# A change to a kernel

A Trainium2 kernel in raw Bass. Each change is traced through the code before it is run; then its result is given, and at the end why.

## The inputs

From the reference program:

~~~python
kernel_name = 'mk_gnn_ffn_d1_gnn_r8_44c12b'
~~~

The reference program's inputs, by name, type and shape:

~~~text
x: float32 [6250, 256]
src: int32 [106250]
dst: int32 [106250]
edge_type_400: int32 [106250]
L0_gnn_rel1: float32 [400, 256]
L0_gnn_W_in1: float32 [256, 256]
L0_gnn_W_out1: float32 [256, 256]
L0_gnn_W_loop1: float32 [256, 256]
L0_gnn_b1: float32 [256]
L0_gnn_rel2: float32 [400, 256]
L0_gnn_W_in2: float32 [256, 256]
L0_gnn_W_out2: float32 [256, 256]
L0_gnn_W_loop2: float32 [256, 256]
L0_gnn_b2: float32 [256]
L0_gnn_res: float32 [1]
L0_gnn_mu_w: float32 [256, 256]
L0_gnn_mu_b: float32 [256]
L0_ffn_Wr: float32 [256, 8]
L0_ffn_br: float32 [8]
L0_ffn_W1: float32 [8, 256, 512]
L0_ffn_b1: float32 [8, 512]
L0_ffn_W2: float32 [8, 512, 256]
L0_ffn_b2: float32 [8, 256]
L0_ffn_gamma: float32 [256]
L0_ffn_beta: float32 [256]
~~~

## The kernel

This version passes the check below. Parts that the changes do not touch are left out, as marked.

~~~python
from contextlib import ExitStack
import concourse.bass as bass
from concourse import mybir
ALU = mybir.AluOpType
# ... lines 5 to 11 stand in the diff
ds = bass.ds
P = 128
NODES, DIM = 6250, 256
DC = DIM // P
CHUNK = 2 * P
CHUNKS = -(-NODES // CHUNK)
NODES_PAD = CHUNKS * CHUNK
EDGES = 106250
HALF = EDGES // 2
GROUP = 4
RING = 16
GROUPS_IN_RING = RING // GROUP
TILES_HALF = -(-HALF // (P * RING)) * RING
TILES = 2 * TILES_HALF
GROUPS = TILES // GROUP
STEPS = TILES // RING
WIN = 64
HOT_ACT = 2
WINDOWS = -(-NODES // WIN)
ACC_W = NODES_PAD
# ... lines 32 to 40 stand in the diff
assert 0 < REST and 2 * REST <= P
HID = 512
HC = HID // P
EXPERTS = 8
# ... lines 45 to 49 left out
def wait_past(eng, sem, value):
    if not isinstance(value, int) or value > 0:
        eng.wait_ge(sem, value)
def wait_apart(eng, sem, value, passed):
    if not isinstance(value, int) or value > 0:
        eng.wait_ge(sem, value)
        eng.sem_inc(passed, 1)
# ... lines 57 to 74 left out
class Scope:
# ... lines 76 to 82 left out
    def sb(self, name, shape, dt=F32):
        return self.ctx.enter_context(self.nc.sbuf_tensor(f"{self.name}_{name}", shape, dt))
    def ps(self, name, shape, dt=F32):
        return self.ctx.enter_context(self.nc.psum_tensor(f"{self.name}_{name}", shape, dt))
    def sem(self, name):
        self.sems.append(self.nc.alloc_semaphore(f"{self.name}_{name}"))
        return self.sems[-1]
def rows_of(dram, c):
    return dram[ds(c * CHUNK, CHUNK), :].rearrange("(j p) d -> p j d", p=P)
def product(pe, out, a, b, first=True, last=True):
# ... lines 93 to 105 stand in the diff
        gmin = group_max[:, 0]
        gmax = group_max[:, 1]
        half_at = s.sb("half_at", [P, GROUPS])
        acc_at = s.sb("acc_at", [P, GROUPS])
        span = s.sb("span", [P, GROUPS])
# ... lines 111 to 115 left out
        mv = s.sb("mv", [P, BUFS, 2, 2])
        rstd = s.sb("rstd", [P, BUFS, 2])
# ... lines 118 to 125 stand in the diff
        zeroed = s.sem("zeroed")
        chain = s.sem("chain")
# ... lines 128 to 136 left out
        passed = s.sem("passed")
        block = ctx.enter_context(nc.Block())
# ... lines 139 to 145 stand in the diff
                wait_past(sp, emb_done, c + 1 - BUFS)
                sp.dma_start(x_rows[:, b], rows_of(x, c)).then_inc(x_in[b], 16)
            def store(c, b, n):
                sp.wait_ge(emb_done, c + 1)
                sp.dma_start(rows_of(emb, c), e_rows[:, b]).then_inc(stored[b], 16)
                sp.wait_ge(copied, c + 1)
                sp.dma_start(emb_t[ds(c, 1)].rearrange("o p f -> p (o f)"),
                             e_t[:, b].rearrange("p k n -> p (k n)")).then_inc(stored[b], 16)
# ... lines 154 to 160 stand in the diff
        def _(pool):
            pool.memset(K["ident"][:], 0.0).then_inc(consts, 1)
            pool.memset(K["ones_r"][:].bitcast(F32), 1.0).then_inc(consts, 1)
            pool.iota(K["type_of"][:], [[P, RCHUNKS]], base=0, channel_multiplier=1,
                      allow_small_or_imprecise_dtypes=True).then_inc(consts, 1)
            pool.memset(K["minus_half"][:], -0.5).then_inc(consts, 1)
            pool.memset(K["eps"][:], EPS).then_inc(consts, 1)
            pool.memset(K["zeros"][:], 0.0).then_inc(consts, 1)
            pool.iota(K["node_iota"][:], [[1, WIN]], base=0, channel_multiplier=0,
                      allow_small_or_imprecise_dtypes=True).then_inc(consts, 1)
            pool.iota(half_at[:], [[ACC_W, 2], [0, GROUPS // 2]], base=0, channel_multiplier=0,
                      allow_small_or_imprecise_dtypes=True).then_inc(consts, 1)
# ... lines 173 to 179 stand in the diff
            def inverse_deviation(c, b, n):
                pool.wait_ge(mv_done, 2 * c + 2)
                wait_past(pool, emb_done, c + 1 - BUFS)
                pool.tensor_tensor(rstd[:, b], mv[:, b, :, 1], K["eps"][:], ALU.add).then_inc(rstd_done, 1)
                pool.wait_ge(rstd_done, 2 * c + 1)
                pool.tensor_tensor(rstd[:, b], rstd[:, b], K["minus_half"][:, 0:2], ALU.pow).then_inc(rstd_done, 1)
            over_chunks(pool, (0, inverse_deviation), ring=BUFS)
        @block.vector
        def _(dve):
# ... lines 189 to 200 stand in the diff
            def moments(c, b, n):
                dve.wait_ge(x_in[b], 16 * (n + 1))
# ... lines 203 to 205 left out
                for j in range(2):
                    wait_apart(dve, stats_done, 2 * c + 1 + j, passed)
                    dve.bn_aggr(mv[:, b, j], stats[:, b, j]).then_inc(mv_done, 1)
            def normalize(c, b, n):
# ... lines 210 to 212 left out
                for j in range(2):
                    ins = dve.tensor_scalar(e_rows[:, b, j], x_rows[:, b, j], mv[:, b, j, 0:1],
                                            rstd[:, b, j:j + 1], ALU.subtract, ALU.mult)
                ins.then_inc(emb_done, 1)
            over_chunks(dve, (0, moments), (1, normalize), ring=BUFS)
            dve.wait_ge(reduced, 1)
            dve.wait_ge(consts, 9)
            dve.tensor_tensor(span[:], gmax, gmin, ALU.add).then_inc(chain, 1)
# ... lines 221 to 227 stand in the diff
            dve.tensor_copy(K["acc_at"][:], acc_at[:]).then_inc(chain, 1)
            dve.tensor_reduce(span_max[:], span[:], AX_X, ALU.max).then_inc(chain, 1)
            dve.wait_ge(chain, 12)
            dve.tensor_copy(K["span"][:], span_max[:]).then_inc(chain, 1)
            dve.tensor_scalar(K["type_of"][32:64, FULL:], K["type_of"][32:64, FULL:], -32.0, None,
# ... lines 233 to 238 stand in the diff
            def transpose(c, b, n):
                pe.wait_ge(emb_done, c + 1)
                wait_past(pe, copied, c + 1 - BUFS)
                for k in range(DC):
                    for j in range(2):
                        ins = pe.transpose(tr[b][:, k, j * P:(j + 1) * P],
                                           e_rows[:, b, j, k * P:(k + 1) * P], K["ident"][:])
                ins.then_inc(tr_done, 1)
            over_chunks(pe, (0, transpose), ring=BUFS)
        @block.scalar
        def _(act):
            def copy(c, b, n):
                act.wait_ge(tr_done, c + 1)
                wait_past(act, stored[b], 32 * n)
                act.copy(e_t[:, b], tr[b][:]).then_inc(copied, 1)
            def clear(c, b, n):
# ... lines 255 to 263 stand in the diff
    def turn(i, q):
        for lag, stage in stages:
            step = i + (q - lag) // GROUPS_IN_RING
            g = GROUPS_IN_RING * i + q - lag
            if not isinstance(g, int) or 0 <= g < GROUPS:
                stage(g, (q - lag) % GROUPS_IN_RING, step)
    apart = 2 if rolled else STEPS
    for i in range(apart):
        for q in range(GROUPS_IN_RING):
            turn(i, q)
    if rolled:
        with eng.Fori(apart, STEPS) as i:
            for q in range(GROUPS_IN_RING):
# ... lines 277 to 289 stand in the diff
        m_hi = s.sb("m_hi", [P, 2, GROUP, DIM + 2], F32R)
        m_lo = s.sb("m_lo", [P, 2, GROUP, DIM], F32R)
        sel = s.sb("sel", [P, GROUPS_IN_RING, (GROUP + 1) * WIN], F32R)
        sums_sb = s.sb("sums_sb", [WIN, 2, DIM + 2])
# ... lines 294 to 305 stand in the diff
        hot_act = s.sem("hot_act")
        rel_done = s.sem("rel_done")
        selected = s.sem("selected")
        messages = s.sem("messages")
        hi_done = s.sem("hi_done")
        lo_done = s.sem("lo_done")
        filled = s.sem("filled")
        summed = s.sem("summed")
        sums_copied = s.sem("sums_copied")
        turned = s.sem("turned")
        acc_added = s.sem("acc_added")
        deg_added = s.sem("deg_added")
        win_step = s.sem("win_step")
        win_selected = s.sem("win_selected")
        win_summed = s.sem("win_summed")
        win_added = s.sem("win_added")
# ... lines 322 to 344 stand in the diff
                                            bass.IndirectOffsetOnAxis(ap=at, axis=0)).then_inc(gathered[q], 16)
            over_groups(pool, (0, gather))
        @block.scalar
        def _(act):
            act.dma_start(rel_sb[:, 0:FULL, :], rel[0:FULL * P, :].rearrange("(c p) d -> p c d", p=P))\
               .then_inc(rel_in, 16)
            act.wait_ge(rel_zero, 1)
            for at in (0, 32):
                act.dma_start(rel_sb[at:at + REST, FULL, :], rel[FULL * P:RELS, :]).then_inc(rel_in, 16)
# ... lines 354 to 366 stand in the diff
                                         bias=1.0, scale=-1.0)
                ins.then_inc(hot_act, 1)
            def copy_sums(g, q, i):
                act.wait_ge(summed, g + 1)
                wait_past(act, turned, g - 1)
# ... lines 372 to 380 stand in the diff
            dve.memset(sel[:].bitcast(F32), 0.0).then_inc(filled, 1)
            dve.memset(m_hi[:, :, :, DIM:].bitcast(F32), 0.0).then_inc(filled, 1)
            dve.wait_ge(filled, 2)
            dve.memset(m_hi[:, :, :, DIM:DIM + 1].bitcast(F32), 1.0).then_inc(filled, 1)
# ... lines 385 to 387 left out
            dve.tensor_tensor(rel_lo[:], rel_sb[:, 0:FULL, :], rel_hi[:, 0:FULL, :].bitcast(F32),
                              ALU.subtract).then_inc(rel_split, 1)
# ... lines 390 to 411 stand in the diff
                                         dst.unsqueeze(2).to_broadcast([P, GROUP, WIN]), ALU.is_equal)
            def add(b, base, acc_at, added, counted):
                part = K["acc"][:, ds(acc_at, WIN), :]
                dve.tensor_tensor(part, part, sums_t[b][:, 0:DC, :].rearrange("p k n -> p n k"),
                                  ALU.add).then_inc(added, 1)
                if first:
                    part = K["deg"][:, ds(base, WIN)]
                    dve.tensor_tensor(part, part, sums_t[b][:, DC, :], ALU.add).then_inc(counted, 1)
            def short():
                def one_window(g, q, i):
                    wait_past(dve, summed, g + 1 - GROUPS_IN_RING)
# ... lines 423 to 440 stand in the diff
                    with dve.Fori(0, WINDOWS) as w:
                        dve.wait_ge(win_step, g * (2 * WINDOWS + 1) + 2 * w + 1)
                        dve.tensor_scalar(win_base[:], win_base[:], float(WIN), None, ALU.add).then_inc(win_step, 1)
                        dve.wait_ge(win_step, g * (2 * WINDOWS + 1) + 2 * w + 2)
                        dve.tensor_scalar(shifted[:], K["dst"][:, ds(GROUP * g, GROUP)], win_base[:, 0:1], None,
                                          ALU.subtract).then_inc(win_step, 1)
                        dve.wait_ge(win_step, g * (2 * WINDOWS + 1) + 2 * w + 3)
# ... lines 448 to 454 stand in the diff
                short()
            with dve.Else():
                long()
        @block.tensor
# ... lines 459 to 468 stand in the diff
                            ins = pe.matmul(rg[q % 2][:, t, :], hot[:, q % 2, c, t * P:(t + 1) * P], part[:, c, :],
                                            start=(c == 0 and part is rel_hi), stop=(c == FULL))
                ins.then_inc(rel_done, 1)
            def short():
# ... lines 473 to 479 stand in the diff
                        ins = pe.matmul(sums[q % 2][:, 0:DIM], lhs, m_lo[:, q % 2, t, :], start=False,
                                        stop=(t == GROUP - 1))
# ... lines 482 to 490 stand in the diff
                    if first:
                        ins = pe.transpose(sums_t[q % 2][:, DC, :],
# ... lines 493 to 499 stand in the diff
                        for part in (m_hi, m_lo):
                            for t in range(GROUP):
                                ins = pe.matmul(sums_t[0][:, k, :], part[:, q % 2, t, k * P:(k + 1) * P],
                                                sel[:, q, t * WIN:(t + 1) * WIN], start=(part is m_hi and t == 0),
                                                stop=(part is m_lo and t == GROUP - 1))
                    if first:
                        for t in range(GROUP):
                            ins = pe.matmul(sums_t[0][:, DC, :], K["ones_r"][:], sel[:, q, t * WIN:(t + 1) * WIN],
                                            start=(t == 0), stop=(t == GROUP - 1))
                    return ins
                def all_windows(g, q, i):
                    wait_apart(pe, lo_done, g + 1, passed)
                    with pe.Fori(0, WINDOWS) as w:
                        pe.wait_ge(win_selected, g * WINDOWS + w + 1)
                        pe.wait_ge(win_added, g * WINDOWS + w + 1)
                        if first:
                            pe.wait_ge(win_deg, g * WINDOWS + w + 1)
# ... lines 517 to 523 stand in the diff
            with pe.Else():
                long()
def phase_dense(nc, K, layer, prev_t, next_t, next_rows, W_in, W_out, W_loop, b, tail=None):
    first = layer == 0
    with ExitStack() as ctx:
        s = Scope(nc, ctx, f"dense{layer}")
        n_mat = 3 if first else 4
# ... lines 531 to 585 left out
        passed = s.sem("passed")
        act_passed = s.sem("act_passed")
        sp_passed = s.sem("sp_passed")
        def sums(h, c):
# ... lines 590 to 596 left out
        block = ctx.enter_context(nc.Block())
# ... lines 598 to 603 left out
        def _(sp):
# ... lines 605 to 610 left out
            if not first:
                sp.dma_start(mub_sb[:], mu_b.partition_broadcast(P)).then_inc(w_in, 16)
                sp.dma_start(K["wr"][:], Wr.rearrange("(c p) e -> p c e", p=P)).then_inc(route_in, 16)
                sp.dma_start(K["br"][:], br.partition_broadcast(P)).then_inc(route_in, 16)
            def load(c, b, n, d, m):
                wait_past(sp, h_done, c + 1 - DEEP)
                sp.dma_start(prev[:, d].rearrange("p k n -> p (k n)"),
                             prev_t[ds(c, 1)].rearrange("o p f -> p (o f)")).then_inc(prev_in[d], 16)
# ... lines 619 to 640 left out
            for k in range(2):
                times = (CHUNKS + 1 - k) // 2
                sp.wait_ge(rows_out[k], 16 * times)
                sp.wait_ge(t_out[k] if first else x2_out[k], 16 * times)
        @block.gpsimd
        def _(pool):
# ... lines 647 to 657 left out
            def add_bias(c, b, n, d, m):
                pool.wait_ge(x_in[b], 16 * (n + 1))
                pool.tensor_tensor(xb[:, b], xb[:, b], mub_sb[:].unsqueeze(1).to_broadcast([P, 2, DIM]),
                                   ALU.add).then_inc(xb_done, 1)
            def inverse_deviation(c, b, n, d, m):
                pool.wait_ge(mv_done, 2 * c + 2)
                wait_past(pool, rows_done, c - 1)
                pool.tensor_tensor(rstd[:, b], mv[:, b, :, 1], K["eps"][:], ALU.add).then_inc(rstd_done, 1)
# ... lines 666 to 679 left out
        def _(dve):
# ... lines 681 to 696 left out
                dve.scalar_tensor_tensor(h_t[:, b], h_t[:, b], K["res"][:, 0:1], prev[:, d], ALU.mult,
                                         ALU.add).then_inc(h_done, 1)
# ... lines 699 to 708 left out
            def normalize(c, b, n, d, m):
# ... lines 710 to 712 left out
                for j in range(2):
                    ins = dve.tensor_scalar(rows[:, b, j], x2[:, b, j], mv[:, b, j, 0:1], rstd[:, b, j:j + 1],
# ... lines 715 to 728 left out
        def _(pe):
            pe.wait_ge(w_split, 2)
            def linear(c, b, n, d, m):
# ... lines 732 to 735 left out
                for o in range(DC):
# ... lines 737 to 740 left out
                    for h in range(2):
                        for k in range(DC):
                            ins = product(pe, lin[b][:, o, :], [v[:, h, k, cols] for v in w],
                                          [v[:, b, h, k] for v in scaled], False, h == 1 and k == DC - 1)
                ins.then_inc(lin_done, 1)
            def to_rows(c, b, n, d, m):
                pe.wait_ge(h_done, c + 1)
                wait_past(pe, rows_done, c - 1)
                for j in range(2):
                    for k in range(DC):
                        ins = pe.transpose(tr[b][:, j, k * P:(k + 1) * P], h_t[:, b, k, j * P:(j + 1) * P],
                                           K["ident"][:])
                ins.then_inc(tr_done, 1)
            def project(c, b, n, d, m):
                pe.wait_ge(h_lo, c + 1)
                wait_past(pe, x2_done, c - 1)
                for j in range(2):
                    for k in range(DC):
                        ins = product(pe, mu[b][:, j, :], [v[:, k, j * P:(j + 1) * P] for v in h_parts],
                                      [v[:, 3, k, :] for v in w], k == 0, k == DC - 1)
                ins.then_inc(mu_done, 1)
            def to_columns(c, b, n, d, m):
                pe.wait_ge(rows_done, c + 1)
                wait_past(pe, cols_hi, c - 1)
                for k in range(DC):
                    for j in range(2):
                        ins = pe.transpose(tr[b][:, k, j * P:(j + 1) * P], rows[:, b, j, k * P:(k + 1) * P],
# ... lines 768 to 829 left out
def phase_ffn(nc, K, x2_dram, xl_dram, W1, b1, W2, b2, gamma, beta, out):
    with ExitStack() as ctx:
        s = Scope(nc, ctx, "ffn")
        U = TOP * HC
        area = K["in_deg"][:]
        used = 0
        def carve(*shape, part):
# ... lines 837 to 840 left out
            at = part[:, used:used + size]
# ... lines 842 to 905 left out
        passed = s.sem("passed")
        block = ctx.enter_context(nc.Block())
        @block.sync
        def _(sp):
            sp.dma_start(affine[:, 0], gamma.partition_broadcast(P)).then_inc(small_in, 16)
            sp.dma_start(affine[:, 1], beta.partition_broadcast(P)).then_inc(small_in, 16)
            sp.wait_ge(top_ready, 1)
            chosen = [sp.value_load(top_i[0:1, k:k + 1], min_val=0, max_val=EXPERTS - 1) for k in range(TOP)]
            for k, e in enumerate(chosen):
                sp.dma_start(w1_raw[:, k], W1[ds(e, 1)].rearrange("o (c p) f -> p (o c) f", p=P)).then_inc(w1_in[k], 16)
                sp.dma_start(b1_sb[:, k], b1[ds(e, 1)].rearrange("o (c p) -> p (o c)", p=P),
                             allow_slow_non_contiguous=True).then_inc(b1_in, 16)
            for k, e in enumerate(chosen):
                sp.dma_start(w2_raw[:, k], W2[ds(e, 1)].rearrange("o (c p) d -> p (o c) d", p=P)).then_inc(experts_in, 16)
                sp.dma_start(b2_sb[:, k], b2[ds(e, 1)].rearrange("o d -> (o d)").partition_broadcast(P)).then_inc(experts_in, 16)
            def load(c, b, n):
                wait_past(sp, o_done, c - 1)
                sp.dma_start(xl[:, b], rows_of(xl_dram, c)).then_inc(rows_in[b], 16)
                sp.dma_start(x2[:, b], rows_of(x2_dram, c)).then_inc(rows_in[b], 16)
            def store(c, b, n):
                sp.wait_ge(o_done, c + 1)
                sp.dma_start(rows_of(out, c), o[:, b]).then_inc(stored[b], 16)
            over_chunks(sp, (0, load), (2, store))
            for k in range(2):
                sp.wait_ge(stored[k], 16 * ((CHUNKS + 1 - k) // 2))
        @block.gpsimd
        def _(pool):
            pool.wait_ge(small_in, 32)
            pool.wait_ge(weighted, 4)
            def add_bias(c, b, n):
                pool.wait_ge(rows_in[b], 32 * (n + 1))
                pool.tensor_tensor(xl[:, b], xl[:, b], affine[:, 2].unsqueeze(1).to_broadcast([P, 2, DIM]),
                                   ALU.add).then_inc(biased, 1)
                pool.tensor_tensor(x2[:, b], x2[:, b], affine[:, 1].unsqueeze(1).to_broadcast([P, 2, DIM]),
                                   ALU.add).then_inc(biased, 1)
            def inverse_deviation(c, b, n):
                pool.wait_ge(mv_done, 2 * c + 2)
                wait_past(pool, z_done, 2 * c - 2)
                pool.tensor_tensor(rstd[:, b], mv[:, b, :, 1], K["eps"][:], ALU.add).then_inc(rstd_done, 1)
                pool.wait_ge(rstd_done, 2 * c + 1)
                pool.tensor_tensor(rstd[:, b], rstd[:, b], K["minus_half"][:, 0:2], ALU.pow).then_inc(rstd_done, 1)
            over_chunks(pool, (0, add_bias), (0, inverse_deviation))
        @block.vector
        def _(dve):
            links = 0
            def link(ins):
                nonlocal links
                links += 1
                ins.then_inc(routed, 1)
# ... lines 955 to 957 left out
            dve.tensor_copy(mean_b, mean[:].unsqueeze(2).to_broadcast([P, DC, P])).then_inc(mean_ready, 1)
# ... lines 959 to 984 left out
            for k in range(TOP):
                dve.tensor_scalar(w2_raw[:, k], w2_raw[:, k], w_top[:, k:k + 1], None, ALU.mult).then_inc(weighted, 1)
            dve.tensor_scalar(affine[:, 2], b2_sb[:, 0], w_top[:, 0:1], None, ALU.mult).then_inc(weighted, 1)
            dve.wait_ge(weighted, 3)
            dve.scalar_tensor_tensor(affine[:, 2], b2_sb[:, 1], w_top[:, 1:2], affine[:, 2], ALU.mult,
                                     ALU.add).then_inc(weighted, 1)
# ... lines 991 to 994 left out
            def low(half):
                def stage(c, b, n):
                    dve.wait_ge(hid_hi, 2 * c + half + 1)
                    at = slice(half * U // 2, (half + 1) * U // 2)
# ... lines 999 to 1001 left out
            def moments(c, b, n):
                dve.wait_ge(down_done, c + 1)
                dve.wait_ge(biased, 2 * c + 2)
                dve.tensor_tensor(y[:, b], down[b][:], xl[:, b], ALU.add).then_inc(y_done, 1)
# ... lines 1006 to 1008 left out
                for j in range(2):
                    wait_apart(dve, stats_done, 2 * c + 1 + j, passed)
                    dve.bn_aggr(mv[:, b, j], stats[:, b, j]).then_inc(mv_done, 1)
            def finish(c, b, n):
                dve.wait_ge(rstd_done, 2 * c + 2)
                for j in range(2):
                    dve.tensor_scalar(y[:, b, j], y[:, b, j], mv[:, b, j, 0:1], rstd[:, b, j:j + 1],
                                      ALU.subtract, ALU.mult).then_inc(z_done, 1)
                dve.wait_ge(z_done, 2 * c + 2)
                dve.tensor_tensor(y[:, b], y[:, b], affine[:, 0].unsqueeze(1).to_broadcast([P, 2, DIM]),
                                  ALU.mult).then_inc(g_done, 1)
                dve.wait_ge(g_done, c + 1)
                wait_past(dve, stored[b], 16 * n)
                dve.tensor_tensor(o[:, b], y[:, b], x2[:, b], ALU.add).then_inc(o_done, 1)
            over_chunks(dve, (2, moments), (0, low(0)), (2, finish), (0, low(1)), (0, w2_low))
        @block.tensor
        def _(pe):
            pe.wait_ge(mean_ready, 1)
            for k in range(DC):
                ins = pe.matmul(route[:, 0:EXPERTS], mean_b[:, k], K["wr"][:, k], start=(k == 0), stop=(k == DC - 1))
            ins.then_inc(logits_done, 1)
            def widen(c, b, n):
                for u in range(U):
                    if isinstance(c, int) and c == 0 and u % HC == 0:
                        pe.wait_ge(w1_lo, u // HC + 1)
                    wait_past(pe, gelu_done, U * c + u - 3)
                    for k in range(DC):
                        ins = product(pe, up[u % 4][:, 0:CHUNK],
                                      [w[:, u // HC, k, (u % HC) * P:(u % HC + 1) * P] for w in w1],
                                      [K["ln_parts"][:, part, ds(c, 1), k].rearrange("p o n -> p (o n)") for part in range(2)],
                                      k == 0, k == DC - 1)
                    ins.then_inc(up_done, 1)
            def narrow(c, b, n):
                pe.wait_ge(hid_lo, 2 * c + 2)
                wait_past(pe, y_done, c - 1)
                if isinstance(c, int) and c == 0:
                    pe.wait_ge(w2_split, 2)
                for j in range(2):
                    for u in range(U):
                        ins = product(pe, down[b][:, j, :], [h[:, b, u, j * P:(j + 1) * P] for h in hid],
                                      [w[:, u // HC, u % HC] for w in w2],
                                      u == 0, u == U - 1)
                ins.then_inc(down_done, 1)
            over_chunks(pe, (0, widen), (1, narrow))
        @block.scalar
        def _(act):
# ... lines 1055 to 1059 left out
            for k in range(TOP):
                act.wait_ge(w1_in[k], 16)
                act.copy(w1[0][:, k], w1_raw[:, k]).then_inc(w1_hi, 1)
            act.wait_ge(b1_in, 16 * TOP)
            def w2_high(c, *place):
                if isinstance(c, int) and c == 0:
                    act.wait_ge(weighted, 2)
                    act.copy(w2[0], w2_raw).then_inc(w2_split, 1)
# ... lines 1068 to 1076 left out
            def high(half):
                def stage(c, b, n):
                    act.wait_ge(gelu_done, U * c + (half + 1) * U // 2)
                    wait_past(act, down_done, c - 1)
                    act.copy(hid[0][:, b, half * U // 2:(half + 1) * U // 2], full[:, half]).then_inc(hid_hi, 1)
                return stage
            over_chunks(act, (0, gelu(0)), (0, high(0)), (0, gelu(1)), (0, high(1)), (0, w2_high))
def build(nc, a, out):
    emb = nc.dram_tensor("emb", [NODES_PAD, DIM], F32, kind="Internal").ap()
    emb_t = nc.dram_tensor("emb_t", [CHUNKS, P, DC * CHUNK], F32, kind="Internal").ap()
# ... lines 1087 to 1093 stand in the diff
        def keep(name, shape, dt=F32):
            K[name] = ctx.enter_context(nc.sbuf_tensor(name, shape, dt))
        for name, shape, alias, alias_shape in (("acc", [P, 2 * ACC_W, DC], "ln_parts", [P, 2, CHUNKS, DC, CHUNK]),
                                                ("deg", [P, ACC_W], "in_deg", [P, ACC_W])):
            at = -(-nc.sbuf_base // 32) * 32
            keep(name, shape)
            K[alias] = nc.alloc_sbuf_tensor_at(alias, alias_shape, F32R, offset=at)
# ... lines 1101 to 1106 stand in the diff
        keep("eps", [P, 2])
        keep("zeros", [P, CHUNK, DC])
        keep("node_iota", [P, WIN])
        keep("res", [P, 1])
# ... lines 1111 to 1125 stand in the diff
                    a["L0_gnn_b2"], (a["x"], a["L0_gnn_mu_w"], a["L0_gnn_mu_b"], x2, xl, a["L0_ffn_Wr"],
                                          a["L0_ffn_br"]))
# ... lines 1128 to 1141 left out
    arrays["src"] = np.ascontiguousarray(by_tiles(arrays["src"], 0).T)
    arrays["edge_type_400"] = by_tiles(arrays["edge_type_400"], 0).reshape(-1)
    arrays["dst"] = np.ascontiguousarray(by_tiles(arrays["dst"], FAR).T)
# ... lines 1145 to 1153 left out
~~~

## The check

Each version is built for the chip and then run in the instruction-level simulator with its race detector on. The run must end, and the outputs must be finite and agree with the reference within bounds. A version can fail by a data race, a semaphore race, a deadlock, NaN or inf, wrong values, a read of memory that it has not written, or a refusal by the build. The simulator fills memory that was never written with NaN and refuses most reads of bytes that still belong to an earlier tile.

## Change 1, to the kernel above

~~~diff
--- before.py
+++ after.py
@@ -5,7 +5,6 @@
 ACT = mybir.ActivationFunctionType
 F32 = mybir.dt.float32
 I32 = mybir.dt.int32
-I16 = mybir.dt.int16
 U32 = mybir.dt.uint32
 F32R = mybir.dt.float32r
 AX_X = mybir.AxisListType.X
@@ -32,9 +31,8 @@
 assert NODES - 1 + WIN <= ACC_W
 FAR = 16384
 RELS = 400
-COPIES = 4
-SHARE = P // COPIES
-PAIR = 2 * GROUP * P
+TYPE_ROWS = GROUPS // 2
+assert TYPE_ROWS <= P
 FULL = RELS // P
 REST = RELS - FULL * P
 RCHUNKS = FULL + 1
@@ -93,13 +91,12 @@
     pe.matmul(out, a[1], b[0], start=first, stop=False)
     pe.matmul(out, a[0], b[1], start=False, stop=False)
     return pe.matmul(out, a[0], b[0], start=False, stop=last)
-def phase_setup(nc, K, x, dst_tiles, src_tiles, res, emb, emb_t, types, types_16):
+def phase_setup(nc, K, x, dst_tiles, src_tiles, res, emb, emb_t, types):
     with ExitStack() as ctx:
         s = Scope(nc, ctx, "set")
         dst_i = s.sb("dst_i", [P, TILES], I32)
         neg = s.sb("neg", [P, TILES])
-        types_i = s.sb("types_i", [P, TILES], I32)
-        types_h = s.sb("types_h", [P, TILES], I16)
+        types_i = s.sb("types_i", [P, 2 * GROUP * P], I32)
         real = s.sb("real", [P, TILES])
         row_max = s.sb("row_max", [P, 2, GROUPS])
         group_max = s.sb("group_max", [P, 2, GROUPS])
@@ -118,8 +115,6 @@
         tr = [s.ps(f"tr{b}", [P, DC, CHUNK]) for b in range(BUFS)]
         dst_in = s.sem("dst_in")
         types_in = s.sem("types_in")
-        types_cast = s.sem("types_cast")
-        types_out = s.sem("types_out")
         res_in = s.sem("res_in")
         src_in = s.sem("src_in")
         consts = s.sem("consts")
@@ -139,7 +134,7 @@
         @block.sync
         def _(sp):
             sp.dma_start(dst_i[:], dst_tiles).then_inc(dst_in, 16)
-            sp.dma_start(types_i[:], types.rearrange("(p k) -> p k", p=P)).then_inc(types_in, 16)
+            sp.dma_start(types_i[0:TYPE_ROWS], types.rearrange("(p k) -> p k", p=TYPE_ROWS)).then_inc(types_in, 16)
             sp.dma_start(K["res"][:], res.partition_broadcast(P)).then_inc(res_in, 16)
             sp.dma_start(K["src"][:], src_tiles).then_inc(src_in, 16)
             def load(c, b, n):
@@ -154,7 +149,6 @@
             over_chunks(sp, (0, load), (3, store), ring=BUFS)
             sp.wait_ge(res_in, 16)
             sp.wait_ge(src_in, 16)
-            sp.wait_ge(types_out, 16 * COPIES)
             for b in range(BUFS):
                 sp.wait_ge(stored[b], 32 * -(-(CHUNKS - b) // BUFS))
         @block.gpsimd
@@ -173,7 +167,7 @@
             pool.wait_ge(consts, 8)
             pool.affine_select(out=K["ident"][:], in_=K["ident"][:], compare_op=ALU.not_equal, fill=1.0,
                                base=0, pattern=[[-1, P]], channel_multiplier=1).then_inc(consts, 1)
-            pool.wait_ge(chain, 5)
+            pool.wait_ge(chain, 6)
             pool.partition_all_reduce(group_max[:].rearrange("p h g -> p (h g)"),
                                       row_max[:].rearrange("p h g -> p (h g)"), P,
                                       bass.bass_isa.ReduceOp.max).then_inc(reduced, 1)
@@ -189,12 +183,12 @@
             dve.wait_ge(dst_in, 16)
             dve.tensor_copy(K["dst"][:], dst_i[:]).then_inc(chain, 1)
             dve.wait_ge(types_in, 16)
-            dve.tensor_copy(types_h[:], types_i[:]).then_inc(types_cast, 1)
+            dve.tensor_copy(K["typ"][0:TYPE_ROWS], types_i[0:TYPE_ROWS]).then_inc(chain, 1)
             dve.wait_ge(chain, 1)
             dve.tensor_scalar(neg[:], K["dst"][:], -1.0, None, ALU.mult).then_inc(chain, 1)
             dve.scalar_tensor_tensor(real[:], K["dst"][:], float(FAR), K["dst"][:],
                                      ALU.is_lt, ALU.mult).then_inc(chain, 1)
-            dve.wait_ge(chain, 3)
+            dve.wait_ge(chain, 4)
             for h, v in enumerate((neg, real)):
                 dve.tensor_reduce(row_max[:, h], v[:].rearrange("p (g t) -> p g t", t=GROUP), AX_X,
                                   ALU.max).then_inc(chain, 1)
@@ -221,7 +215,6 @@
             dve.tensor_tensor(K["dst_rel"][:].rearrange("p (g t) -> p g t", t=GROUP),
                               K["dst"][:].rearrange("p (g t) -> p g t", t=GROUP),
                               gmin.unsqueeze(2).to_broadcast([P, GROUPS, GROUP]), ALU.add).then_inc(chain, 1)
-            dve.tensor_scalar(K["base"][:], gmin, -1.0, None, ALU.mult).then_inc(chain, 1)
             dve.tensor_tensor(acc_at[:], half_at[:], gmin, ALU.subtract).then_inc(chain, 1)
             dve.tensor_copy(K["half_at"][:], half_at[:]).then_inc(chain, 1)
             dve.wait_ge(chain, 10)
@@ -233,6 +226,7 @@
                               ALU.add).then_inc(chain, 1)
             dve.wait_ge(chain, 14)
             dve.tensor_scalar(K["minus_type"][:], K["type_of"][:], -1.0, None, ALU.mult).then_inc(chain, 1)
+            dve.tensor_copy(K["ident_r"][:], K["ident"][:]).then_inc(chain, 1)
         @block.tensor
         def _(pe):
             pe.wait_ge(consts, 9)
@@ -255,9 +249,6 @@
                 for h in range(2):
                     act.copy(K["acc"][:, ds(h * ACC_W + c * CHUNK, CHUNK), :], K["zeros"][:]).then_inc(zeroed, 1)
                 act.copy(K["deg"][:, ds(c * CHUNK, CHUNK)], K["zeros"][:, :, 0]).then_inc(zeroed, 1)
-            act.wait_ge(types_cast, 1)
-            for r in range(COPIES):
-                act.dma_start(types_16[ds(r, 1)].rearrange("o (p k) -> p (o k)", p=P), types_h[:]).then_inc(types_out, 16)
             act.wait_ge(consts, 8)
             over_chunks(act, (0, copy), (0, clear), ring=BUFS)
 def over_groups(eng, *stages, rolled=False):
@@ -277,13 +268,13 @@
                 turn(i, q)
     for t in range(max(lag for lag, _ in stages)):
         turn(STEPS + t // GROUPS_IN_RING, t % GROUPS_IN_RING)
-def phase_edges(nc, K, layer, nodes, rel, types):
+def phase_edges(nc, K, layer, nodes, rel):
     first = layer == 0
     with ExitStack() as ctx:
         s = Scope(nc, ctx, f"edge{layer}")
         rel_hi = s.sb("rel_hi", [P, RCHUNKS, DIM], F32R)
         rel_lo = s.sb("rel_lo", [P, FULL, DIM], F32R)
-        typ = s.sb("typ", [P, GROUPS_IN_RING // 2, 2, GROUP * P], I16)
+        pick = s.sb("pick", [P, P], F32R)
         hot = s.sb("hot", [P, 2, RCHUNKS, GROUP * P], F32R)
         xg = s.sb("xg", [P, RING, DIM])
         rel_sb = xg[:, RING - RCHUNKS:RING, :]
@@ -294,12 +285,15 @@
         shifted = s.sb("shifted", [P, GROUP])
         win_base = s.sb("win_base", [P, 1])
         rg = [s.ps(f"rg{b}", [P, GROUP, DIM]) for b in range(2)]
-        sums = [s.ps(f"sums{b}", [P, DIM + 2]) for b in range(2)]
-        sums_t = [s.ps(f"sums_t{b}", [P, DC + 1, WIN]) for b in range(2)]
+        typ = [s.ps(f"typ{b}", [P, GROUP * P]) for b in range(2)]
+        small = [s.ps(f"small{b}", [P, 512]) for b in range(2)]
+        sums = [v[:, 0:DIM + 2] for v in small]
+        sums_t = [v[:, 512 - (DC + 1) * WIN:].rearrange("p (k n) -> p k n", n=WIN) for v in small]
         rel_zero = s.sem("rel_zero")
         rel_in = s.sem("rel_in")
         rel_split = s.sem("rel_split")
-        typ_in = [s.sem(f"typ_in{b}") for b in range(GROUPS_IN_RING // 2)]
+        picked = s.sem("picked")
+        typ_done = s.sem("typ_done")
         gathered = [s.sem(f"gathered{q}") for q in range(GROUPS_IN_RING)]
         hot_done = s.sem("hot_done")
         distances = s.sem("distances")
@@ -322,23 +316,12 @@
         win_deg = s.sem("win_deg")
         passed = s.sem("passed")
         block = ctx.enter_context(nc.Block())
-        @block.sync
-        def _(sp):
-            def load(g, q, i):
-                if q % 2 == 0:
-                    wait_past(sp, hot_done, g + 2 - GROUPS_IN_RING)
-                    wait_past(sp, hot_act, g + 2 - GROUPS_IN_RING)
-                    for r in range(COPIES):
-                        sp.dma_start(typ[r * SHARE:(r + 1) * SHARE, q // 2].rearrange("p a e -> p (a e)"),
-                                     types[ds(r, 1), ds(g * GROUP * P, PAIR)].rearrange("o e -> (o e)").partition_broadcast(SHARE))\
-                          .then_inc(typ_in[q // 2], 16)
-            over_groups(sp, (0, load))
         @block.gpsimd
         def _(pool):
             def gather(g, q, i):
                 if isinstance(g, int) and g == GROUPS_IN_RING - 1:
                     pool.wait_ge(rel_split, 3)
-                wait_past(pool, lo_done, g + 1 - GROUPS_IN_RING)
+                wait_past(pool, messages, g + 1 - GROUPS_IN_RING)
                 for t in range(GROUP):
                     at = K["src"][:, GROUP * g + t:GROUP * g + t + 1]
                     pool.indirect_dma_start(xg[:, GROUP * q + t, :], None, nodes,
@@ -354,13 +337,14 @@
             def high(g, q, i):
                 act.wait_ge(messages, g + 1)
                 wait_past(act, summed, g - 1)
-                act.copy(m_hi[:, q % 2, :, 0:DIM], xg[:, GROUP * q:GROUP * (q + 1), :]).then_inc(hi_done, 1)
-            def one_hot(g, q, i):
-                act.wait_ge(typ_in[q // 2], 16 * COPIES * (i + 1))
+                act.copy(m_hi[:, q % 2, :, 0:DIM], rg[q % 2][:]).then_inc(hi_done, 1)
+            def distance(g, q, i):
+                act.wait_ge(typ_done, g + 1)
                 wait_past(act, rel_done, g - 1)
                 for c in range(HOT_ACT):
-                    act.activation(hot[:, q % 2, c], typ[:, q // 2, q % 2], ACT.Abs,
+                    act.activation(hot[:, q % 2, c], typ[q % 2][:], ACT.Abs,
                                    bias=K["minus_type"][:, c:c + 1]).then_inc(distances, 1)
+            def one_hot(g, q, i):
                 for c in range(HOT_ACT):
                     act.wait_ge(distances, HOT_ACT * g + c + 1)
                     ins = act.activation(hot[:, q % 2, c], hot[:, q % 2, c].bitcast(F32), ACT.Relu,
@@ -372,9 +356,9 @@
                 act.copy(sums_sb[:, q % 2], sums[q % 2][0:WIN, :]).then_inc(sums_copied, 1)
             widest = act.value_load(K["span"][0:1, 0:1], min_val=0, max_val=2 * FAR)
             with act.If(widest < WIN):
-                over_groups(act, (4, copy_sums), (0, one_hot), (2, high), rolled=True)
+                over_groups(act, (0, distance), (2, high), (0, one_hot), (4, copy_sums))
             with act.Else():
-                over_groups(act, (0, one_hot), (2, high), rolled=True)
+                over_groups(act, (0, distance), (2, high), (0, one_hot), rolled=True)
         @block.vector
         def _(dve):
             dve.memset(rel_sb[:, FULL, :], 0.0).then_inc(rel_zero, 1)
@@ -390,22 +374,20 @@
             dve.tensor_tensor(rel_hi[32:32 + REST, FULL, :], rel_sb[32:32 + REST, FULL, :],
                               rel_hi[32:32 + REST, FULL, :].bitcast(F32), ALU.subtract).then_inc(rel_split, 1)
             def one_hot(g, q, i):
-                dve.wait_ge(typ_in[q // 2], 16 * COPIES * (i + 1))
-                wait_past(dve, rel_done, g - 1)
+                dve.wait_ge(distances, HOT_ACT * (g + 1))
                 for c in range(HOT_ACT, RCHUNKS):
-                    ins = dve.tensor_scalar(hot[:, q % 2, c], typ[:, q // 2, q % 2], K["type_of"][:, c:c + 1], None,
+                    ins = dve.tensor_scalar(hot[:, q % 2, c], typ[q % 2][:], K["type_of"][:, c:c + 1], None,
                                             ALU.is_equal)
                 ins.then_inc(hot_done, 1)
             def message(g, q, i):
                 at = slice(GROUP * q, GROUP * (q + 1))
                 dve.wait_ge(gathered[q], 16 * GROUP * (i + 1))
                 dve.wait_ge(rel_done, g + 1)
-                dve.tensor_tensor(xg[:, at, :], xg[:, at, :], rg[q % 2][:], ALU.mult).then_inc(messages, 1)
+                dve.tensor_tensor(rg[q % 2][:], xg[:, at, :], rg[q % 2][:], ALU.mult).then_inc(messages, 1)
             def low(g, q, i):
                 dve.wait_ge(hi_done, g + 1)
                 wait_past(dve, summed, g - 1)
-                dve.tensor_tensor(m_lo[:, q % 2], xg[:, GROUP * q:GROUP * (q + 1), :],
-                                  m_hi[:, q % 2, :, 0:DIM].bitcast(F32),
+                dve.tensor_tensor(m_lo[:, q % 2], rg[q % 2][:], m_hi[:, q % 2, :, 0:DIM].bitcast(F32),
                                   ALU.subtract).then_inc(lo_done, 1)
             def select(out, dst):
                 return dve.tensor_tensor(out, K["node_iota"][:].unsqueeze(1).to_broadcast([P, GROUP, WIN]),
@@ -423,18 +405,23 @@
                     select(sel[:, q, 0:GROUP * WIN].rearrange("p (t n) -> p t n", n=WIN),
                            K["dst_rel"][:, ds(GROUP * g, GROUP)]).then_inc(selected, 1)
                 def add_window(g, q, i):
-                    base = dve.value_load(K["base"][0:1, ds(g, 1)], min_val=0, max_val=ACC_W - WIN) if first else None
-                    acc_at = dve.value_load(K["acc_at"][0:1, ds(g, 1)], min_val=0, max_val=2 * ACC_W - WIN)
+                    half_at = 0 if g < GROUPS // 2 else ACC_W
+                    acc_at = dve.value_load(K["acc_at"][0:1, ds(g, 1)], min_val=half_at, max_val=half_at + ACC_W - WIN)
                     dve.wait_ge(turned, g + 1)
                     wait_past(dve, acc_added, g)
                     if first:
                         wait_past(dve, deg_added, g)
-                    add(q % 2, base, acc_at, acc_added, deg_added)
-                over_groups(dve, (0, one_hot), (1, one_window), (2, message), (5, add_window), (3, low), rolled=True)
+                    add(q % 2, acc_at - half_at, acc_at, acc_added, deg_added)
+                over_groups(dve, (2, message), (1, one_window), (5, add_window), (0, one_hot), (2, low))
             def long():
                 dve.sem_inc(win_added, 1)
                 if first:
                     dve.sem_inc(win_deg, 1)
+                def pick_row(g, q, i):
+                    if q % 2 == 0:
+                        wait_past(dve, typ_done, g)
+                        dve.tensor_copy(pick[0:TYPE_ROWS], K["ident"][0:TYPE_ROWS, ds(2 * i + q // 2, 1)]
+                                        .to_broadcast([TYPE_ROWS, P])).then_inc(picked, 1)
                 def all_windows(g, q, i):
                     half_at = dve.value_load(K["half_at"][0:1, ds(g, 1)], min_val=0, max_val=ACC_W)
                     dve.memset(win_base[:], -float(WIN)).then_inc(win_step, 1)
@@ -448,7 +435,7 @@
                         select(sel[:, q, 0:GROUP * WIN].rearrange("p (t n) -> p t n", n=WIN), shifted[:]).then_inc(win_selected, 1)
                         dve.wait_ge(win_summed, g * WINDOWS + w + 1)
                         add(0, w * WIN, half_at + w * WIN, win_added, win_deg)
-                over_groups(dve, (0, one_hot), (2, message), (3, low), (3, all_windows), rolled=True)
+                over_groups(dve, (0, pick_row), (2, message), (0, one_hot), (2, low), (3, all_windows), rolled=True)
                 dve.wait_ge(win_added, GROUPS * WINDOWS + 1)
             widest = dve.value_load(K["span"][0:1, 0:1], min_val=0, max_val=2 * FAR)
             with dve.If(widest < WIN):
@@ -459,10 +446,20 @@
         def _(pe):
             pe.wait_ge(rel_split, 3)
             pe.wait_ge(filled, 3)
+            def spread_types(g, q, i):
+                wait_past(pe, hot_done, g - 1)
+                wait_past(pe, hot_act, g - 1)
+                if isinstance(g, int):
+                    row = K["ident_r"][0:TYPE_ROWS, g // 2:g // 2 + 1].to_broadcast([TYPE_ROWS, P])
+                else:
+                    pe.wait_ge(picked, 2 * i + q // 2 + 1)
+                    row = pick[0:TYPE_ROWS, :]
+                pe.matmul(typ[q % 2][:], row, K["typ"][0:TYPE_ROWS, q % 2 * GROUP * P:(q % 2 + 1) * GROUP * P],
+                          start=True, stop=True).then_inc(typ_done, 1)
             def relation_rows(g, q, i):
                 pe.wait_ge(hot_done, g + 1)
                 pe.wait_ge(hot_act, g + 1)
-                wait_past(pe, messages, g - 1)
+                wait_past(pe, lo_done, g - 1)
                 for t in range(GROUP):
                     for c in range(RCHUNKS):
                         for part in (rel_hi, rel_lo) if c < FULL else (rel_hi,):
@@ -473,7 +470,9 @@
                 def one_window(g, q, i):
                     pe.wait_ge(selected, g + 1)
                     pe.wait_ge(lo_done, g + 1)
-                    wait_past(pe, sums_copied, g - 1)
+                    wait_past(pe, acc_added, g - 1)
+                    if first:
+                        wait_past(pe, deg_added, g - 1)
                     for t in range(GROUP):
                         lhs = sel[:, q, t * WIN:t * WIN + P]
                         pe.matmul(sums[q % 2][:], lhs, m_hi[:, q % 2, t, :], start=(t == 0), stop=False)
@@ -482,9 +481,6 @@
                     ins.then_inc(summed, 1)
                 def turn_over(g, q, i):
                     pe.wait_ge(sums_copied, g + 1)
-                    if first:
-                        wait_past(pe, deg_added, g - 1)
-                    wait_apart(pe, acc_added, g - 1, passed)
                     for k in range(DC):
                         ins = pe.transpose(sums_t[q % 2][:, k, :], sums_sb[:, q % 2, k * P:(k + 1) * P],
                                            K["ident"][0:WIN, 0:WIN])
@@ -493,7 +489,7 @@
                                            sums_sb[:, q % 2, DIM:DIM + 1].to_broadcast([WIN, P]),
                                            K["ident"][0:WIN, 0:WIN])
                     ins.then_inc(turned, 1)
-                over_groups(pe, (1, relation_rows), (3, one_window), (4, turn_over), rolled=True)
+                over_groups(pe, (0, spread_types), (1, relation_rows), (3, one_window), (4, turn_over))
             def long():
                 def sum_window(q):
                     for k in range(DC):
@@ -517,7 +513,7 @@
                         sum_window(q).then_inc(win_summed, 1)
                     pe.wait_ge(win_added, (g + 1) * WINDOWS + 1)
                     pe.sem_inc(summed, 1)
-                over_groups(pe, (1, relation_rows), (3, all_windows), rolled=True)
+                over_groups(pe, (0, spread_types), (1, relation_rows), (3, all_windows), rolled=True)
             widest = pe.value_load(K["span"][0:1, 0:1], min_val=0, max_val=2 * FAR)
             with pe.If(widest < WIN):
                 short()
@@ -1087,7 +1083,6 @@
     h = nc.dram_tensor("h", [NODES_PAD, DIM], F32, kind="Internal").ap()
     h_t = nc.dram_tensor("h_t", [CHUNKS, P, DC * CHUNK], F32, kind="Internal").ap()
     x2 = nc.dram_tensor("x2", [NODES_PAD, DIM], F32, kind="Internal").ap()
-    types_16 = nc.dram_tensor("types_16", [COPIES, TILES * P], I16, kind="Internal").ap()
     xl = nc.dram_tensor("xl", [NODES_PAD, DIM], F32, kind="Internal").ap()
     with ExitStack() as ctx:
         K = {}
@@ -1101,6 +1096,7 @@
             assert nc.sbuf_base == at + 4 * shape[1] * (shape[2] if len(shape) == 3 else 1)
         keep("ident", [P, P])
         keep("ones_r", [P, P], F32R)
+        keep("ident_r", [P, P], F32R)
         keep("type_of", [P, RCHUNKS])
         keep("minus_type", [P, RCHUNKS])
         keep("minus_half", [P, 2])
@@ -1111,15 +1107,15 @@
         keep("node_sums", [P, DC, CHUNKS])
         with ExitStack() as edge_tables:
             for name, shape, dt in (("dst", [P, TILES], F32), ("dst_rel", [P, TILES], F32),
-                                    ("base", [P, GROUPS], I32), ("acc_at", [P, GROUPS], I32),
+                                    ("acc_at", [P, GROUPS], I32),
                                     ("half_at", [P, GROUPS], I32), ("span", [P, 1], I32),
-                                    ("src", [P, TILES], I32)):
+                                    ("src", [P, TILES], I32), ("typ", [P, 2 * GROUP * P], F32R)):
                 K[name] = edge_tables.enter_context(nc.sbuf_tensor(name, shape, dt))
-            phase_setup(nc, K, a["x"], a["dst"], a["src"], a["L0_gnn_res"], emb, emb_t, a["edge_type_400"], types_16)
-            phase_edges(nc, K, 0, emb, a["L0_gnn_rel1"], types_16)
+            phase_setup(nc, K, a["x"], a["dst"], a["src"], a["L0_gnn_res"], emb, emb_t, a["edge_type_400"])
+            phase_edges(nc, K, 0, emb, a["L0_gnn_rel1"])
             phase_dense(nc, K, 0, emb_t, h_t, h, a["L0_gnn_W_in1"], a["L0_gnn_W_out1"], a["L0_gnn_W_loop1"],
                         a["L0_gnn_b1"])
-            phase_edges(nc, K, 1, h, a["L0_gnn_rel2"], types_16)
+            phase_edges(nc, K, 1, h, a["L0_gnn_rel2"])
         keep("wr", [P, DC, EXPERTS])
         keep("br", [P, EXPERTS])
         phase_dense(nc, K, 1, h_t, None, None, a["L0_gnn_W_in2"], a["L0_gnn_W_out2"], a["L0_gnn_W_loop2"],
~~~

### Trace

1. Hunks in order.
- The I16 name goes; COPIES, SHARE and PAIR give way to `TYPE_ROWS = GROUPS // 2`.
- Setup: `types_i` becomes [P, 1024] I32; `types_h`, `types_cast`, `types_out` and DRAM `types_16` go. `K["typ"]` (F32R) is filled on `chain`, `K["base"]` goes, `K["ident_r"]` comes; waits 5 to 6 and 3 to 4.
- Edges, memory: SBUF `typ` goes, `pick` comes. PSUM: `typ[2]`, `small[2]`, with `sums` and `sums_t` as views of `small`.
- Edges, semaphores: `typ_in` goes; `picked` and `typ_done` come. The sync block goes; gather waits on `messages`.
- ACT: `high` reads `rg`; `distance` is split off; the short path is unrolled.
- DVE: one_hot reads PSUM, message works in place in `rg`, low reads `rg`; `add_window` uses one value_load; `pick_row` is new.
- PE: `spread_types` is new; relation_rows waits on `lo_done`; one_window takes over the `acc_added` and `deg_added` waits.
- Build: table list and calls.

2. Shapes. HALF = 53125, so TILES_HALF = 26*16 = 416, TILES = 832, GROUPS = 208, STEPS = 52, TYPE_ROWS = 104. The types number 832*128 = 106496 = 104*1024, so row r holds groups 2r and 2r+1. The slice `q % 2 * GROUP * P` picks the half, and q%2 = g%2. Group 207 uses row 103, second half: correct.

3. `chain`. Now dst copy 1, typ 2, neg 3, real 4, row_max 5 and 6 (pool waits 6), span 7, dst_rel 8, acc_at 9, half_at 10 (wait 10), K.acc_at 11, span_max 12 (wait 12), K.span 13, type_of 14 (wait 14). Every later constant still matches. Can `dve.wait_ge(chain, 1)` be met by the typ copy in place of the dst copy? Both are on VectorE, whose queue the Trainium skill's PSUM page calls strict FIFO, so the first increment belongs to the dst copy. The same prefix form, two increments outstanding and a wait for the first, stands in `act.wait_ge(distances, HOT_ACT * g + c + 1)`. `ident_r` reads `ident` after `dve.wait_ge(consts, 9)`, and eight constants plus affine_select make nine.

4. PSUM size. Each `rg` is 4*256*4 = 4096 bytes, two banks, four for the pair. `typ` takes 2 banks and `small` 2: eight of eight. `sums` is columns 0 to 257 and `sums_t` 320 to 511, disjoint.

5. SBUF in the edge phase, padding to 32 bytes. Kept: 128000 for acc and deg, plus 4224 for ident, ones_r, ident_r, four small tensors, zeros, node_iota, res and node_sums = 132224. Tables: 3*3328 + 2*832 + 32 + 4096 = 15776. Phase: 4096 + 3072 + 512 + 16384 + 16384 + 8256 + 8192 + 5120 + 2080 + 64 = 64160. Total 212160, against about 212,800. It fits by about 650 bytes; the net growth is 192. Dense0 grows by 3776 bytes, and its allocations are left out, so its total cannot be formed.

6. Does sharing a bank break accumulation? In PE turn T come spread(T), relation(T-1), one_window(T-3), turn_over(T-4). The eight window matmuls are consecutive on the queue, and turn_over(T-4) targets the other `small`. A start flag clears bits only over finished groups. Before window(g) overwrites bank g%2, `wait_past(pe, acc_added, g - 1)` requires adds 0..g-2, and layer 0 also waits `deg_added`. ScalarE's copy_sums(g) follows `summed` g+1, hence add(g-2) has left that bank; turn_over(g) waits `sums_copied` g+1. No collision on `small`.

7. `typ` banks. ACT and DVE both read `typ[g%2]`, and the PSUM page makes even two reads of one bank an error. DVE waits `distances >= HOT_ACT * (g + 1)`, after both ACT reads (g=0: 2; g=207: 416). PE's spread(g) waits hot_done and hot_act g-1, so group g-2 has finished reading. DVE's dropped `rel_done` wait on `hot` is carried by ACT's `wait_past(act, rel_done, g - 1)` ahead of those distances.

8. `rg`. PE writes g after lo_done g-1, so low(g-2) is done, and that implied hi(g-2). DVE's message waits rel_done g+1; ACT's high waits messages g+1; DVE's low waits hi_done g+1. The parties take strict turns per parity. Message and low each take one PSUM input, the other from SBUF; message's PSUM output is fp32. `xg` is read only by message now, so gather's `messages` wait g-3 frees slot q exactly.

9. Deadlock, short path, turn T. ACT: distance(T), high(T-2), one_hot(T), copy_sums(T-4). DVE: message(T-2), select(T-1), add(T-5), one_hot(T), low(T-2).
- PE spread(T) needs hots T-2; relation(T-1) needs hots T-1 and low(T-3): all turn T-1 or earlier.
- window(T-3) needs add(T-5) in DVE's turn T, reached after message(T-2) (relation in PE's turn T-1) and turn_over(T-5) (turn T-1).
- turn_over(T-4) needs copy_sums(T-4), last in ACT's turn T; ACT needs spread(T), already issued, message(T-2) and window(T-4), turn T-1.
- DVE's low needs high(T-2) and window(T-4).
At T=0 only spread, distance and the one_hots run; at T=100 the same order holds; the tail T=208..212 drops the out-of-range stages. No cycle.

10. Long path. pick_row runs for every even g, so `picked` reaches 2i+q//2+1 in time; its overwrite waits typ_done >= g. PE uses `pick` only for register g (i >= 2); columns reach 2*51+1 = 103. DVE turn T: pick(T) needs spread(T-1), one_hot(T) needs spread(T), which PE issues before it enters all_windows(T-3). Low(T-2) needs `summed` T-3, raised in PE's turn T-1. It closes.

11. `add_window`: with g an int on the unrolled path, half_at is 0 for g<104, else 6400. acc_at equals that half plus the group's smallest dst, at most 6249, inside 6336; acc_at - half_at replaces `base`. Do 208 value_loads run out of registers? The passing layer 0 made 17 calls with two loads each; whether registers are recycled the Trainium skill does not say. This stays a residual risk.

12. Operand values: `ident_r` column r broadcast as stationary over 104 written rows selects one row. Types up to 399 times 1.0 plus zeros are exact, and both operands are F32R written by tensor_copy. A zero-step stationary of the same form stands in turn_over's `.to_broadcast([WIN, P])` transpose. The result reaches all 128 partitions, as the old broadcast DMA did.

13. Weighing. No ordering or value fault was found. The riskiest new access is PSUM sharing: `typ` read by two engines, closed by `dve.wait_ge(distances, HOT_ACT * (g + 1))`, and `small`, closed by `wait_past(pe, acc_added, g - 1)`. A build refusal over registers or dense0 space remains possible but unshown. The forecast is a pass.

Verdict before the run: it passes the check (chance of passing: 75 in 100).

### Result

The version passed the check.

## Why change 1 passed

A near version failed with a data race:

~~~text
PsumBankConflict: PSUM bank conflict (core 0): Activation READ(edge0_typ0) and the earlier DVE READ(edge0_typ0) both use PSUM bank 4, partitions 0-31, and nothing orders them: the earlier instruction is DVE instruction #175 and engine Activation is only synchronized with DVE instructions through #173.
[cut]
~~~

From that version to this one (the hunks that bear on the fault; 6 others are left out):

~~~diff
--- before.py
+++ after.py
@@ -374,6 +375,5 @@
                               rel_hi[32:32 + REST, FULL, :].bitcast(F32), ALU.subtract).then_inc(rel_split, 1)
             def one_hot(g, q, i):
-                dve.wait_ge(typ_done, g + 1)
-                wait_past(dve, rel_done, g - 1)
+                dve.wait_ge(distances, HOT_ACT * (g + 1))
                 for c in range(HOT_ACT, RCHUNKS):
                     ins = dve.tensor_scalar(hot[:, q % 2, c], typ[q % 2][:], K["type_of"][:, c:c + 1], None,
~~~

The riskiest place is the one-hot stage, where ScalarE and VectorE now read the same PSUM tile `typ[q % 2]`. In the earlier kernel this tile was in SBUF.

The rule comes from the Trainium skill's PSUM page, and the message agrees: two engines may not read one bank and quadrant at once.

`dve.wait_ge(distances, HOT_ACT * (g + 1))` keeps them apart. With HOT_ACT = 2 the wait is 2 for group 0 and 416 for group 207. VectorE therefore reads only after both `ACT.Abs` activations of its group have completed. In the other direction, `wait_past(pe, hot_done, g - 1)` in `spread_types` holds back group g until VectorE has finished group g-2, and ScalarE's next read of that bank waits on `typ_done`.

The near version waited on `dve.wait_ge(typ_done, g + 1)`, the value that ScalarE's `distance` also waits for in this version, and on `wait_past(dve, rel_done, g - 1)`, which reaches back only to group g-2. Neither wait covers ScalarE's reads of the same group. Both engines were then free at once. The simulator reported Activation READ(edge0_typ0) against DVE instruction #175 on bank 4, with DVE known to Activation only through #173. The two reads are likely of the same group. The message does not print the group.

On a chip. No chip run of this version is shown, and a pass in the simulator leaves that open.

The trace in hindsight. Step 7 decided it: it named the shared `typ` read and the `distances` wait, which the near run confirms.

Step 11 is false in "made 17 calls with two loads each". `add_window` has lag 5 and out-of-range groups are skipped, so the rolled layer 0 emitted 3 + 4 + 5 = 12 calls, or 24 loads.

Step 8 is false in "`xg` is read only by message now". The relation split also reads it through `rel_sb`; `pool.wait_ge(rel_split, 3)` guards that read before group 3's gather.

The step 5 sum recounts to 212160 bytes. Its dense0 doubt rested on left-out lines, and step 11's register doubt on unknown builder behaviour; the pass settles both for this build.

To carry over. When an operand read by two engines moves from SBUF to PSUM, check that one engine's read waits for the other's completion; a shared wait on the producer does not order two reads of one bank.
